# A change to a kernel

A Trainium2 kernel in raw Bass. Each change is traced through the code before it is run; then its result is given, and at the end why.

## The inputs

From the reference program:

~~~python
kernel_name = 'mk_gnn_resnorm_d2_gnn_r64_2a4d6d'
~~~

The reference program's inputs, by name, type and shape:

~~~text
x: float32 [512, 512]
src: int32 [16384]
dst: int32 [16384]
edge_attr_8: float32 [16384, 8]
edge_type_2: int32 [16384]
L0_gnn_Wq: float32 [512, 512]
L0_gnn_bq: float32 [512]
L0_gnn_Wk: float32 [512, 512]
L0_gnn_bk: float32 [512]
L0_gnn_Wv: float32 [512, 512]
L0_gnn_bv: float32 [512]
L0_gnn_Wo: float32 [512, 512]
L0_gnn_bo: float32 [512]
L0_gnn_ln1_g: float32 [512]
L0_gnn_ln1_b: float32 [512]
L0_gnn_ln2_g: float32 [512]
L0_gnn_ln2_b: float32 [512]
L0_gnn_W1: float32 [512, 1024]
L0_gnn_b1: float32 [1024]
L0_gnn_W2: float32 [1024, 512]
L0_gnn_b2: float32 [512]
L1_gnn_basis1: float32 [30, 512, 512]
L1_gnn_att1: float32 [2, 30]
L1_gnn_gate_w1: float32 [2, 512, 1]
L1_gnn_root1: float32 [512, 512]
L1_gnn_bias1: float32 [512]
L1_gnn_basis2: float32 [30, 512, 512]
L1_gnn_att2: float32 [2, 30]
L1_gnn_gate_w2: float32 [2, 512, 1]
L1_gnn_root2: float32 [512, 512]
L1_gnn_bias2: float32 [512]
~~~

## The kernel

This version passes the check below. Parts that the changes do not touch are left out, as marked.

~~~python
from contextlib import ExitStack
import concourse.bass as bass
from concourse import mybir
F32, BF16, F16 = mybir.dt.float32, mybir.dt.bfloat16, mybir.dt.float16
I32, U32 = mybir.dt.int32, mybir.dt.uint32
ALU = mybir.AluOpType
ACT = mybir.ActivationFunctionType
AX = mybir.AxisListType.X
RMAX = bass.bass_isa.ReduceOp.max
P = 128
N = 512
C = 512
# ... lines 13 to 20 stand in the diff
EC = EDGES // P
# ... lines 22 to 32 stand in the diff
RHS_W = UW * BIN
GROUPS = 4
BP = GROUPS * BASES
TILE_ROWS = 4
TILES = C // GROUPS // TILE_ROWS
RING = 4
NO_EDGE = 2.0 ** 100
# ... lines 40 to 46 stand in the diff
    return start, end - step + 1, step
def build(nc, x, src, dst, etype, attr, cols, rows, wq, wk, wv, wo, w1, w2, basis, att, gates, roots, out):
    edge_rows = nc.dram_tensor("edge_rows", (NS * P, FIELDS), F32).ap()
    w_rows = nc.dram_tensor("w_rows", (2, TYPES * GROUPS, P, C), F32).ap()
    ctx = ExitStack()
    with ctx:
        def sb(name, shape, dt=F32):
            return ctx.enter_context(nc.sbuf_tensor(name, shape, dt))
        def sem(name):
            return ctx.enter_context(nc.semaphore(name))
        dense = sb("dense", [P, NC * NM * N])
        mats = dense[:, :].rearrange("p (c a r) -> p c a r", c=NC, a=NM)
        qk = sb("qk", [P, 2 * H * N])
        q_t = qk[:, 0:H * N].rearrange("p (h n) -> p h n", h=H)
        k_t, heads_t = (qk[:, a * N:(a + NC) * N].rearrange("p (c n) -> p c n", c=NC) for a in (H, H + NC))
        v1 = sb("v1", [P, NC, H // 2, 3, D])
        x0 = sb("x0", [P, NC, C])
        ring = sb("ring", [P, RING, TILE_ROWS * C])
        wrows = sb("wrows", [P, 2, 2, C])
        pool_mem = sb("pool_mem", [P, 7200])
# ... lines 67 to 80 stand in the diff
        colv = sb("colv", [P, 4 * 6 + 8])
        bq_scaled = sb("bq_scaled", [P, NC])
        stats = sb("stats", [P, NC, 6])
        mv = sb("mv", [P, NC, 2])
        rstd = sb("rstd", [P, NC])
# ... lines 86 to 92 stand in the diff
            for s in shape:
                n *= s
            size = n * (2 if dt in (BF16, F16) else 4) // 4
            v = base[:, start:start + size]
            v = v if dt == F32 else v.bitcast(dt)
            if len(shape) == 2:
                v = v.rearrange("p (a b) -> p a b", a=shape[0])
# ... lines 100 to 111 stand in the diff
        attr_sb, at = carve(pool_mem, at, [EC, H])
# ... lines 113 to 143 stand in the diff
        none_t, none = probs, ring[:, 3, :].rearrange("p (c n) -> p c n", c=NC)
        row4 = wrows[:, :, :, :].rearrange("p a b n -> p (a b) n")
        wo_sb = ring[:, 0, :].rearrange("p (c n) -> p c n", c=NC)
        w1_sb = ring[:, 1:3, :].rearrange("p a n -> p (a n)").rearrange("p (c n) -> p c n", c=NC)
        w2_sb, root_a, w_a = mats[:, :, 0:2], mats[:, :, 2], mats[:, :, 3:5]
        w_b, root_b = mats[:, :, 5:7], mats[:, :, 7]
        z2, z2_t, x1 = q_t[:, 0:4], q_t[:, 4:8], k_t
        h1_t = exps[:, :, :, :].rearrange("p a c n -> p (a c) n")
        msgs, (junk, at) = exps, carve(pool_mem, H * N, [2, N])
# ... lines 153 to 177 stand in the diff
        score_mm, max_ready, exp_done = sem("score_mm"), sem("max_ready"), sem("exp_done")
        exp_mm, prob_done, value_mm, head_done = (sem(n) for n in (
            "exp_mm", "prob_done", "value_mm", "head_done"))
        late_in, wo_in, w1_in, w2_in = sem("late_in"), sem("wo_in"), sem("w1_in"), sem("w2_in")
        wa_in, wb_in = sem("wa_in"), sem("wb_in")
        x1_mm, gates_in = sem("x1_mm"), sem("gates_in")
        z2_ready, z2_mm, z2_ev = sem("z2_ready"), sem("z2_mm"), sem("z2_ev")
        h1_mm, h1_ev, x2_mm = sem("h1_mm"), sem("h1_ev"), sem("x2_mm")
        y_ready, y_mm, y_ev = sem("y_ready"), sem("y_mm"), sem("y_ev")
        gate_ready, gate_ev = sem("gate_ready"), sem("gate_ev")
# ... lines 188 to 198 stand in the diff
            for layer in range(2):
                rows_of = basis[layer].rearrange("b (g i) o -> (b g) (i o)", g=GROUPS)
                to = w_rows[layer].rearrange("g (m j) o -> g m j o", j=TILE_ROWS)
                def load_tiles(m):
                    for k in range(RING):
                        sp.wait_ge(basis_mm, m + (layer * TILES + k + 1))
                        sp.dma_start(ring[0:BP, k, :], rows_of[:, bass.ds((m + k) * (TILE_ROWS * C), TILE_ROWS * C)])\
                          .then_inc(basis_in[k], 16)
                def store_rows(m):
                    for half in range(2):
                        sp.wait_ge(basis_ev, m + (layer * TILES + 2 * half + 2 + EV0))
                        for j in range(TILE_ROWS):
                            sp.dma_start(to[:, bass.ds(m + 2 * half, 2), j, :],
                                         wrows[32 * j:32 * j + TYPES * GROUPS, half, :, :]).then_inc(w_out[half], 16)
# ... lines 213 to 226 left out
            for layer, (w_to, root_to, w_done) in enumerate(((w_a, root_a, wa_in), (w_b, root_b, wb_in))):
                sp.wait_ge(prob_done, (5, 8)[layer] * NC)
                for c in range(NC):
                    sp.dma_start(w_to[:, c], w_rows[layer].rearrange("(t c) p n -> p c t n", t=TYPES)[:, c]).then_inc(w_done, 16)
                sp.dma_start(root_to, roots[layer].rearrange("(c p) n -> p c n", p=P)).then_inc(w_done, 16)
            sp.wait_ge(head_done, H)
            sp.dma_start(gate_rows, gates.unsqueeze(0).to_broadcast([P, 2 * TYPES, C])).then_inc(gates_in, 16)
            for c in range(NC):
                sp.wait_ge(out_ready, c + 1)
                sp.dma_start(out[c * P:(c + 1) * P, :], g1_out[:, c, :]).then_inc(out_done, 16)
            sp.wait_ge(out_done, 16 * NC)
        @block.gpsimd
        def _(pool):
            pool.iota(iota_bin[:, :], [[1, NBIN]], base=0, channel_multiplier=0,
# ... lines 241 to 247 stand in the diff
                               pattern=[[-1, P]], channel_multiplier=1).then_inc(consts, 1)
# ... lines 249 to 271 stand in the diff
                pool.tensor_copy(stage_idx[:, half, :], edge_idx[:, bass.ds(j, 8)]).then_inc(staged, 1)
                pool.tensor_copy(stage_row[:, half, :, :], fields[:, bass.ds(j, 8), :]).then_inc(staged, 1)
                pool.wait_ge(staged, n)
                pool.sem_inc(stage_go, 1)
                for k in range(8):
                    pool.indirect_dma_start(
                        out=edge_rows, out_offset=bass.IndirectOffsetOnAxis(ap=stage_idx[:, half, k:k + 1], axis=0),
# ... lines 279 to 303 stand in the diff
            act.sem_inc(basis_ev, EV0)
            def roots_of_variance(n):
                for c in range(NC):
                    act.wait_ge(var_ready, NC * n + c + 1)
                    act.activation(rstd[:, c:c + 1], rstd[:, c:c + 1], ACT.Sqrt).then_inc(std_ready, 1)
            def basis_rows(half, n, turn):
                if turn is not None:
                    act.wait_ge(w_out[half], turn)
# ... lines 312 to 317 stand in the diff
            for c in range(NC):
                act.activation(z_t[:, c, :], ps[:, c, :], ACT.Identity, scale=colv[:, c:c + 1],
# ... lines 320 to 345 stand in the diff
            for k in range(STEPS):
                h, r = divmod(k, NC)
                act.wait_ge(max_ready, k + 1)
                if h >= 2:
                    act.wait_ge(exp_mm, NC * (h - 1))
                act.activation(exps[:, h % 2, r, :], ps[:, r, :], ACT.Exp, scale=-1.0,
                               bias=neg_max[:, h, r:r + 1]).then_inc(exp_done, 1)
            roots_of_variance(1)
            act.wait_ge(z2_mm, NC)
            for c in range(NC):
                act.activation(z2_t[:, c, :], ps[:, c, :], ACT.Identity, scale=colv[:, 16 + c:17 + c],
                               bias=colv[:, 20 + c:21 + c]).then_inc(z2_ev, 1)
# ... lines 358 to 361 left out
            for layer in range(2):
                to, done, ev = ((y_t, y_mm, y_ev), (g1_t, g1_mm, g1_ev))[layer]
# ... lines 364 to 366 left out
                act.wait_ge(gate_ready, layer + 1)
                act.activation(gate[:, :, :], gate_dot[:, :, :], ACT.Sigmoid).then_inc(gate_ev, 1)
                act.wait_ge(gate_ev, layer + 1)
                for g in range(TYPES * NC):
                    t, c = divmod(g, NC)
                    act.wait_ge(msg_mm, TYPES * NC * layer + g + 1)
                    act.activation(msgs[:, t, c, :], ps[:, 4 + c, :], ACT.Copy,
                                   scale=gate[:, c, t:t + 1]).then_inc(msg_ev, 1)
            roots_of_variance(3)
        @block.vector
        def _(dve):
            count = [0]
            def step(ins):
# ... lines 380 to 386 stand in the diff
            step(dve.tensor_tensor(onehot_bin, bin_f.unsqueeze(1).to_broadcast([P, NBIN, EC]),
                                   iota_bin[:, :].unsqueeze(2).to_broadcast([P, NBIN, EC]), ALU.is_equal))
            flat_oh = onehot_bin.rearrange("p b e -> p (b e)")
# ... lines 390 to 392 left out
            step(dve.memset(bin_base[:, 0:1], 0.0))
            step(dve.tensor_copy(bin_cum[:, 1:NBIN + 1], running[:, :, EC - 1:EC].rearrange("p b e -> p (b e)")))
            dve.tensor_tensor(bin_cnt[:, :], bin_cum[:, 1:NBIN + 1], bin_cum[:, 0:NBIN], ALU.subtract).then_inc(cnt_ready, 1)
# ... lines 396 to 422 stand in the diff
                    step(dve.reciprocal(rstd[:, c:c + 1], rstd[:, c:c + 1]))
                    dve.tensor_scalar(to[:, c, :], v[:, c, :], mv[:, c, 0:1], rstd[:, c:c + 1], ALU.subtract, ALU.mult)\
                       .then_inc(ready, 1)
                for c in range(NC):
                    arrive(c)
                    step(dve.bn_stats(stats[:, c, :], v[:, c, :]))
                    step(dve.bn_aggr(mv[:, c, :], stats[:, c, :]))
                    dve.tensor_scalar(rstd[:, c:c + 1], mv[:, c, 1:2], EPS, None, ALU.add).then_inc(var_ready, 1)
# ... lines 431 to 474 stand in the diff
            dve.sem_inc(slot_added, ADDED0)
# ... lines 476 to 490 stand in the diff
                dve.tensor_scalar(none_t[:, c, :], none_t[:, c, :], 0.0, NO_EDGE, ALU.is_equal, ALU.mult).then_inc(none_ready, 1)
            def largest(k):
                h, r = divmod(k, NC)
                dve.wait_ge(score_mm, k + 1)
                dve.tensor_tensor_reduce(out=ps[:, r, :], in0=ps[:, r, :], in1=none[:, r, :], scale=1.0, scalar=NO_EDGE,
                                         op0=ALU.add, op1=ALU.min, accum_out=neg_max[:, h, r:r + 1]).then_inc(max_ready, 1)
            def prob(k):
                h, c = divmod(k, NC)
                dve.wait_ge(exp_mm, k + 1)
                if h >= 1:
# ... lines 501 to 521 stand in the diff
                    step(dve.tensor_tensor(x0[:, k - STEPS, :], x0[:, k - STEPS, :], row4[:, 0, :], ALU.add))
            def bring_x1(c):
                dve.wait_ge(x1_mm, c + 1)
# ... lines 525 to 534 left out
            def gate_dots(layer, v, c):
                for t in range(TYPES):
                    ins = dve.tensor_tensor_reduce(out=junk[:, t, :], in0=v[:, c, :], in1=gate_rows[:, TYPES * layer + t, :],
                                                   scale=1.0, scalar=0.0, op0=ALU.mult, op1=ALU.add,
# ... lines 539 to 562 left out
        def _(pe):
            mm = nc.tensor.matmul
            def transpose_rows(v, r, bank, ready, done):
                pe.wait_ge(ready, r + 1)
                for c in range(NC):
                    last = nc.tensor.transpose(ps[:, bank + c, r * P:(r + 1) * P], v[:, r, c * P:(c + 1) * P], ident[:, :])
                last.then_inc(done, 1)
            def product(bank, pairs, done=None, start=True, stop=True):
                for i, (l, r) in enumerate(pairs):
                    last = mm(ps[:, bank, :], l, r, start=start and i == 0, stop=stop and i == len(pairs) - 1)
                if done is not None:
                    last.then_inc(done, 1)
            def then_transposes(make, v, bank, ready, done):
                for n in range(NC):
                    make(n)
                    if n >= 1:
                        transpose_rows(v, n - 1, bank, ready, done)
                transpose_rows(v, NC - 1, bank, ready, done)
            def basis_tile(layer, k, n, turn):
# ... lines 582 to 632 stand in the diff
                transpose_rows(none_t, r, 0, none_ready, none_mm)
            pe.wait_ge(basis_ev, 2 * TILES + EV0)
            def scores(k):
# ... lines 636 to 640 left out
                mm(ps[:, r, :], q_t[:, h, r * P:(r + 1) * P], k_t[:, h // 2, :], start=True, stop=True).then_inc(score_mm, 1)
            def transpose_exps(k):
# ... lines 643 to 646 left out
                for r in range(NC):
                    last = nc.tensor.transpose(ps[:, 4 + k % 2, r * P:(r + 1) * P], exps[:, h % 2, r, c * P:(c + 1) * P],
# ... lines 649 to 730 left out
~~~

## The check

Each version is built for the chip and then run in the instruction-level simulator with its race detector on. The run must end, and the outputs must be finite and agree with the reference within bounds. A version can fail by a data race, a semaphore race, a deadlock, NaN or inf, wrong values, a read of memory that it has not written, or a refusal by the build. The simulator fills memory that was never written with NaN and refuses most reads of bytes that still belong to an earlier tile.

## Change 1, to the kernel above

~~~diff
--- before.py
+++ after.py
@@ -13,8 +13,6 @@
 NC = C // P
 H = 8
 D = C // H
-SLOT_TURN = 16
-TILED = 128
 HID = 1024
 NH = HID // P
 EDGES = 16384
@@ -22,11 +20,17 @@
 TYPES = 2
 BASES = 30
 EPS = 1e-5
+QKV_BANKS = (0, 1, 2, 3, 6, 7)
 SCALE = 1.0 / 8.0
 BIN = 16
 NBIN = N // BIN
-NS = 160
-FIELDS = 12
+GROUP = 2 * P
+NS = 192
+PAIRS = NS // 2
+FIELDS = 15
+FIRST_SLOTS = 16
+FIRST = 24
+SLOT_TURN, TILED = 16, 32
 NM = H + TYPES
 UW = 3 * H + TYPES
 HI_W, LO_W = NM * BIN, H * BIN
@@ -40,7 +44,7 @@
 TINY = 1e-37
 STEPS = H * NC
 EXP_LAG, VALUE_LAG = 5, 7
-ADDED0, MM0, TILE0, EV0 = 2, 4, RING, 2
+ADDED0, MM0, TILE0, EV0 = 4, 4, RING, 2
 COLS = ["L0_gnn_ln1_g", "L0_gnn_ln1_b", "L0_gnn_bq", "L0_gnn_bk", "L0_gnn_ln2_g", "L0_gnn_ln2_b", "L0_gnn_b1"]
 ROWS = ["L0_gnn_bv", "L0_gnn_bo", "L0_gnn_b2", "L1_gnn_bias1", "L1_gnn_bias2"]
 def span(start, end, step):
@@ -67,14 +71,13 @@
         stage_idx = sb("stage_idx", [P, 2, 8], U32)
         stage_row = sb("stage_row", [P, 2, 8, FIELDS])
         ident = sb("ident", [P, P])
-        ident_b = sb("ident_b", [P, P], BF16)
         tri = sb("tri", [P, P])
         ones = sb("ones", [P, P])
-        zero_blk = sb("att_blk", [P, 2, 32])
+        att_blk = sb("att_blk", [P, 2, 32])
         iota_node = sb("iota_node", [P, N], F16)
-        iota_bin = sb("iota_bin", [P, NBIN])
-        iota_src = sb("iota_src", [P, BIN])
-        iota_slot = sb("iota_slot", [1, NS])
+        iota_bin = sb("iota_bin", [P, NBIN], F16)
+        iota_src = sb("iota_src", [P, BIN], BF16)
+        iota_pair = sb("iota_pair", [1, PAIRS])
         group_diff = sb("group_diff", [P, TYPES, GROUPS], I32)
         group_mask = sb("group_mask", [P, TYPES, GROUPS])
         att_sb = sb("att_sb", [BP, 2, TYPES])
@@ -86,7 +89,7 @@
         neg_max = sb("neg_max", [P, H, NC])
         gate_dot = sb("gate_dot", [P, NC, TYPES])
         gate = sb("gate", [P, NC, TYPES])
-        slot_off = sb("slot_off", [1, NS], I32)
+        pair_off = sb("pair_off", [1, PAIRS], I32)
         ps = ctx.enter_context(nc.psum_tensor("ps", [P, 8, 512], F32))
         def carve(base, start, shape, dt=F32):
             n = 1
@@ -100,12 +103,24 @@
             elif len(shape) == 3:
                 v = v.rearrange("p (a b c) -> p a b c", a=shape[0], b=shape[1])
             return v, start + size
-        onehot_bin, at = carve(dense, 0, [NBIN, EC])
-        running, at = carve(dense, at, [NBIN, EC])
+        onehot_bin, at = carve(dense, 0, [NBIN, EC], F16)
+        running, at = carve(dense, at, [NBIN, EC], F16)
+        places, at = carve(dense, at, [NBIN, EC])
         wqkv, at = carve(dense, at, [3, NC, C])
         z, at = carve(dense, at, [NC, C])
         z_t, at = carve(dense, at, [NC, N])
-        bv_row = dense[:, at:at + C]
+        bv_row, at = carve(dense, at, [C])
+        weight_f, at = carve(dense, at, [EC, H])
+        bin_cum, at = carve(dense, at, [NBIN + 1])
+        bin_base, at = carve(dense, at, [NBIN + 1])
+        bin_cnt, at = carve(dense, at, [NBIN])
+        bin_pairs_i, at = carve(dense, at, [NBIN], I32)
+        bin_pairs_s, at = carve(dense, at, [NBIN], I32)
+        bin_pairs, at = carve(dense, at, [NBIN])
+        bin_off, at = carve(dense, at, [NBIN])
+        bias_max, at = carve(dense, at, [H])
+        bias_top, at = carve(dense, at, [H])
+        assert at <= NC * NM * N
         src_i, at = carve(pool_mem, 0, [EC], I32)
         dst_i, at = carve(pool_mem, at, [EC], I32)
         typ_i, at = carve(pool_mem, at, [EC], I32)
@@ -113,31 +128,21 @@
         fields, at = carve(pool_mem, at, [EC, FIELDS])
         src_lo, at = carve(pool_mem, at, [EC], I32)
         src_hi, at = carve(pool_mem, at, [EC], I32)
-        bin_f, at = carve(pool_mem, at, [EC])
+        bin_f, at = carve(pool_mem, at, [EC], F16)
         pos, at = carve(pool_mem, at, [EC])
         pos_i, at = carve(pool_mem, at, [EC], I32)
         pos_lo, at = carve(pool_mem, at, [EC], I32)
         pos_hi, at = carve(pool_mem, at, [EC], I32)
         edge_idx, at = carve(pool_mem, at, [EC], U32)
-        filler = pool_mem[:, at:at + NS * FIELDS].rearrange("p (s f) -> p s f", f=FIELDS)
-        assert at + NS * FIELDS <= 7200
-        sort_mem = wrows[:, :, :, :].rearrange("p a b n -> p (a b n)")
-        bin_cum, at = sort_mem[:, 0:NBIN + 1], NBIN + 1
-        bin_base, at = sort_mem[:, at:at + NBIN + 1], at + NBIN + 1
-        bin_cnt, at = carve(sort_mem, at, [NBIN])
-        bin_slots_i, at = carve(sort_mem, at, [NBIN], I32)
-        bin_slots_s, at = carve(sort_mem, at, [NBIN], I32)
-        bin_slots, at = carve(sort_mem, at, [NBIN])
-        bin_off, at = carve(sort_mem, at, [NBIN])
-        bias_max, at = carve(sort_mem, at, [H])
-        bias_top, at = carve(sort_mem, at, [H])
+        filler, at = carve(pool_mem, at, [NS // 2, FIELDS])
+        fields_b = fields.rearrange("p e f -> p (e f)").bitcast(BF16).rearrange("p (e f) -> p e f", e=EC)
+        assert at <= 7200
         edges, at = carve(pool_mem, 0, [NS + 2, FIELDS])
-        factors, at = carve(pool_mem, at, [NS, UW], BF16)
+        edges_b = edges.rearrange("p s f -> p (s f)").bitcast(BF16).rearrange("p (s f) -> p s f", s=NS + 2)
+        targets, at = carve(pool_mem, at, [4, N], BF16)
+        rhs, at = carve(pool_mem, at, [4, RHS_W], BF16)
         in_bin, at = carve(pool_mem, at, [NS, BIN], BF16)
-        targets, at_t = carve(pool_mem, at, [4, N], BF16)
-        rhs, at_r = carve(pool_mem, at_t, [4, RHS_W], BF16)
-        weight_f, _ = carve(pool_mem, at, [NS, H])
-        assert at_r <= 7200 and at + NS * H <= 7200
+        assert at <= 7200
         exps, at = carve(pool_mem, 0, [2, NC, N])
         probs, at = carve(pool_mem, at, [NC, N])
         inv_sum, at = carve(pool_mem, at, [N])
@@ -153,25 +158,26 @@
         gate_rows, at = carve(pool_mem, at, [2 * TYPES, C])
         y, y_t, g1_out, g1_t = z2, z2_t, x1, heads_t
         assert at <= 7200
-        edges_in, attr_in, x_in, small_in = sem("edges_in"), sem("attr_in"), sem("x_in"), sem("small_in")
+        src_in, edges_in, attr_in, x_in, small_in = sem("src_in"), sem("edges_in"), sem("attr_in"), sem("x_in"), sem("small_in")
         wqkv_in = sem("wqkv_in")
         consts, bin_const = sem("consts"), sem("bin_const")
-        filled, fill_done = sem("filled"), sem("fill_done")
+        filled, fill_done, pool_done = sem("filled"), sem("fill_done"), sem("pool_done")
         dve_done = sem("dve_done")
         att_ready = sem("att_ready")
         basis_in = [sem(f"basis_in{i}") for i in range(RING)]
         basis_mm, basis_ev = sem("basis_mm"), sem("basis_ev")
         w_out = [sem(f"w_out{i}") for i in range(2)]
-        pmax_ready, top_ready = sem("pmax_ready"), sem("top_ready")
+        pmax_ready, top_ready, weight_ready = sem("pmax_ready"), sem("top_ready"), sem("weight_ready")
         bins_read, bq_ready = sem("bins_read"), sem("bq_ready")
-        cnt_ready, cnt_mm, idx_ready = sem("cnt_ready"), sem("cnt_mm"), sem("idx_ready")
+        cnt_ready, cnt_mm, idx_ready, fields_ready = sem("cnt_ready"), sem("cnt_mm"), sem("idx_ready"), sem("fields_ready")
+        src_lo_ready, dve_fields = sem("src_lo_ready"), sem("dve_fields")
         staged, stage_go = sem("staged"), sem("stage_go")
         scattered = [sem(f"scattered{i}") for i in range(2)]
         sorted_in = sem("sorted_in")
         var_ready, std_ready = sem("var_ready"), sem("std_ready")
         z_ready, z_mm, z_ev = sem("z_ready"), sem("z_mm"), sem("z_ev")
         qk_mm, qk_ev, v_mm, v_ev = sem("qk_mm"), sem("qk_ev"), sem("v_mm"), sem("v_ev")
-        w_exp, factor_ready = sem("w_exp"), sem("factor_ready")
+        in_bin_ready = sem("in_bin_ready")
         target_ready = sem("target_ready")
         rhs_ready, slot_mm, slot_added = sem("rhs_ready"), sem("slot_mm"), sem("slot_added")
         none_ready, none_mm, none_ev = sem("none_ready"), sem("none_mm"), sem("none_ev")
@@ -188,11 +194,24 @@
         msg_mm, msg_ev, agg_mm = sem("msg_mm"), sem("msg_ev"), sem("agg_mm")
         g1_ready, g1_mm, g1_ev = sem("g1_ready"), sem("g1_mm"), sem("g1_ev")
         out_ready, out_done = sem("out_ready"), sem("out_done")
-        n_consts = 11
+        n_consts, early_consts = 11, 6
+        def edge_fields(eng, e, done, base):
+            hi, types, mid, lo = (fields_b[:, e, 4 + a:4 + b] for a, b in (
+                (0, H), (H, H + TYPES), (H + TYPES, 2 * H + TYPES), (2 * H + TYPES, UW)))
+            eng.tensor_copy(fields[:, e, 0:1].rearrange("p e f -> p (e f)"), dst_i[:, e]).then_inc(done, 1)
+            eng.tensor_copy(fields[:, e, 1:2].rearrange("p e f -> p (e f)"), src_lo[:, e]).then_inc(done, 1)
+            first, second = (types[:, :, t:t + 1].rearrange("p e f -> p (e f)") for t in range(TYPES))
+            eng.tensor_scalar(first, typ_i[:, e], 0.0, None, ALU.is_equal).then_inc(done, 1)
+            eng.tensor_tensor(mid, weight_f[:, e], hi, ALU.subtract).then_inc(done, 1)
+            eng.wait_ge(done, base + 4)
+            eng.tensor_scalar(second, first, -1.0, 1.0, ALU.mult, ALU.add).then_inc(done, 1)
+            eng.tensor_tensor(weight_f[:, e], weight_f[:, e], hi, ALU.subtract).then_inc(done, 1)
+            eng.wait_ge(done, base + 6)
+            eng.tensor_tensor(lo, weight_f[:, e], mid, ALU.subtract).then_inc(fields_ready, 1)
         block = ctx.enter_context(nc.Block())
         @block.sync
         def _(sp):
-            sp.dma_start(src_i, src).then_inc(edges_in, 16)
+            sp.dma_start(src_i, src).then_inc(src_in, 16)
             sp.dma_start(attr_sb, attr).then_inc(attr_in, 16)
             sp.dma_start(dst_i, dst).then_inc(edges_in, 16)
             sp.dma_start(typ_i, etype).then_inc(edges_in, 16)
@@ -241,7 +260,9 @@
                       allow_small_or_imprecise_dtypes=True).then_inc(bin_const, 1)
             pool.memset(ones[:, :], 1.0).then_inc(consts, 1)
             pool.memset(ident[:, :], 0.0).then_inc(consts, 1)
-            pool.wait_ge(consts, 2)
+            pool.iota(group_diff[:, :, :], [[0, TYPES], [-1, GROUPS]], base=0, channel_multiplier=1).then_inc(consts, 1)
+            pool.memset(att_blk[:, :, :], 0.0).then_inc(consts, 1)
+            pool.wait_ge(consts, 4)
             pool.affine_select(out=tri[:, :], in_=ones[:, :], compare_op=ALU.is_gt, fill=0.0, base=0,
                                pattern=[[1, P]], channel_multiplier=-1).then_inc(consts, 1)
             pool.affine_select(out=ident[:, :], in_=ident[:, :], compare_op=ALU.not_equal, fill=1.0, base=0,
@@ -249,23 +270,28 @@
             pool.memset(filler, 0.0).then_inc(filled, 1)
             pool.wait_ge(filled, 1)
             pool.memset(filler[:, :, 1:2], -1.0).then_inc(filled, 1)
-            pool.memset(filler[:, :, 4:FIELDS], -80.0).then_inc(filled, 1)
-            pool.wait_ge(filled, 3)
-            pool.dma_start(edge_rows.rearrange("(p s) f -> p s f", s=NS), filler).then_inc(fill_done, 16)
+            pool.wait_ge(filled, 2)
+            for half in range(2):
+                pool.dma_start(edge_rows.rearrange("(k p s) f -> k p s f", k=2, p=P)[half], filler).then_inc(fill_done, 16)
+            pool.wait_ge(pmax_ready, 1)
+            pool.partition_all_reduce(bias_top, bias_max, P, RMAX).then_inc(pool_done, 1)
+            pool.wait_ge(pool_done, 1)
+            pool.tensor_scalar(bias_top, bias_top, -1.0, None, ALU.mult).then_inc(top_ready, 1)
+            pool.wait_ge(edges_in, 32)
+            pool.wait_ge(src_lo_ready, 1)
+            pool.wait_ge(weight_ready, H + 1)
+            edge_fields(pool, slice(0, FIRST), pool_done, 1)
             pool.iota(iota_node[:, :], [[1, N]], base=0, channel_multiplier=0,
                       allow_small_or_imprecise_dtypes=True).then_inc(consts, 1)
             pool.iota(iota_src[:, :], [[1, BIN]], base=0, channel_multiplier=0,
                       allow_small_or_imprecise_dtypes=True).then_inc(consts, 1)
-            pool.iota(iota_slot[:, :], [[1, NS]], base=0, channel_multiplier=0,
+            pool.iota(iota_pair[:, :], [[1, PAIRS]], base=0, channel_multiplier=0,
                       allow_small_or_imprecise_dtypes=True).then_inc(consts, 1)
-            pool.iota(group_diff[:, :, :], [[0, TYPES], [-1, GROUPS]], base=0, channel_multiplier=1).then_inc(consts, 1)
-            pool.memset(zero_blk[:, :, :], 0.0).then_inc(consts, 1)
             pool.memset(q_t, 0.0).then_inc(consts, 1)
             pool.memset(v1[:, :, :, 1, :], 1.0).then_inc(consts, 1)
-            pool.wait_ge(pmax_ready, 1)
-            pool.partition_all_reduce(bias_top[:, :], bias_max[:, :], P, RMAX).then_inc(top_ready, 1)
             pool.wait_ge(idx_ready, 1)
-            pool.wait_ge(fill_done, 16)
+            pool.wait_ge(fill_done, 32)
+            pool.wait_ge(fields_ready, 1)
             def scatter(j, half, turn, n):
                 if turn is not None:
                     pool.wait_ge(scattered[half], turn)
@@ -279,25 +305,33 @@
                         in_=stage_row[:, half, k, :], in_offset=None).then_inc(scattered[half], 16)
             for half in range(2):
                 scatter(8 * half, half, None, 2 * half + 2)
-            with pool.Fori(*span(16, EC, 16)) as j:
+            scatter(16, 0, 8 * 16, 6)
+            pool.wait_ge(idx_ready, 2)
+            pool.wait_ge(fields_ready, 2)
+            scatter(24, 1, 8 * 16, 8)
+            with pool.Fori(*span(32, EC, 16)) as j:
                 for half in range(2):
                     scatter(j + 8 * half, half, j * 8, j // 4 + (2 * half + 2))
             for i in range(2):
                 pool.wait_ge(scattered[i], EC // 2 * 16)
             pool.dma_start(edges[:, 0:NS, :], edge_rows.rearrange("(p s) f -> p s f", s=NS)).then_inc(sorted_in, 16)
-            pool.wait_ge(factor_ready, 1)
-            with pool.Fori(*span(0, NS, 4)) as s:
-                for k in range(4):
-                    pool.wait_ge(slot_mm, s + (k + 1))
-                    pool.tensor_tensor(
-                        rhs[:, k, :].rearrange("p (a r) -> p a r", r=BIN),
-                        factors[:, bass.ds(s + k, 1), :].rearrange("p s a -> p (s a)").unsqueeze(2).to_broadcast([P, UW, BIN]),
-                        in_bin[:, bass.ds(s + k, 1), :].to_broadcast([P, UW, BIN]), ALU.mult).then_inc(rhs_ready, 1)
+            def rhs_slots(start, end):
+                with pool.Fori(*span(start, end, 4)) as s:
+                    for k in range(4):
+                        pool.wait_ge(slot_mm, s + (k + 1))
+                        factors = edges_b[:, bass.ds(s + k, 1), 4:4 + UW].rearrange("p s a -> p (s a)")
+                        pool.tensor_tensor(
+                            rhs[:, k, :].rearrange("p (a r) -> p a r", r=BIN), factors.unsqueeze(2).to_broadcast([P, UW, BIN]),
+                            in_bin[:, bass.ds(s + k, 1), :].to_broadcast([P, UW, BIN]), ALU.mult).then_inc(rhs_ready, 1)
+            pool.wait_ge(in_bin_ready, 1)
+            rhs_slots(0, FIRST_SLOTS)
+            pool.wait_ge(in_bin_ready, 2)
+            rhs_slots(FIRST_SLOTS, NS)
         @block.scalar
         def _(act):
-            act.dma_start(x0[:, :, :], x.rearrange("(c p) n -> p c n", p=P)).then_inc(x_in, 16)
             act.dma_start(att_sb[:, :, :], att).then_inc(small_in, 16)
             act.dma_start(colv[:, :], cols).then_inc(small_in, 16)
+            act.dma_start(x0[:, :, :], x.rearrange("(c p) n -> p c n", p=P)).then_inc(x_in, 16)
             act.dma_start(bv_row, rows[0:1, :].to_broadcast([P, C])).then_inc(small_in, 16)
             for i, w in enumerate((wq, wk, wv)):
                 act.dma_start(wqkv[:, i], w.rearrange("(c p) n -> p c n", p=P)).then_inc(wqkv_in, 16)
@@ -312,6 +346,15 @@
                 for k in range(2):
                     act.wait_ge(basis_mm, n + (k + 1 + TILE0))
                     act.activation(wrows[:, half, k, :], ps[:, 4 + k, :], ACT.Copy).then_inc(basis_ev, 1)
+            act.wait_ge(attr_in, 16)
+            act.wait_ge(top_ready, 1)
+            for h in range(H):
+                act.activation(weight_f[:, :, h:h + 1], attr_sb[:, :, h:h + 1], ACT.Exp,
+                               bias=bias_top[:, h:h + 1]).then_inc(weight_ready, 1)
+            act.wait_ge(weight_ready, H)
+            act.activation(fields_b[:, :, 4:4 + H], weight_f, ACT.Copy).then_inc(weight_ready, 1)
+            for half in range(2):
+                basis_rows(half, 2 * half, None)
             roots_of_variance(0)
             act.wait_ge(small_in, 48)
             act.wait_ge(z_mm, NC)
@@ -320,26 +363,23 @@
                                bias=colv[:, 4 + c:5 + c]).then_inc(z_ev, 1)
             act.wait_ge(bq_ready, 1)
             act.wait_ge(consts, n_consts)
-            for g in range(2 * NC):
+            for g in range(3 * NC):
                 kind, m = divmod(g, NC)
-                act.wait_ge(qk_mm, g + 1)
+                bank = QKV_BANKS[g % len(QKV_BANKS)]
+                if kind < 2:
+                    act.wait_ge(qk_mm, g + 1)
                 if kind == 0:
                     for e in range(2):
                         own = slice(D * e, D * e + D)
-                        act.activation(q_t[own, 2 * m + e, :], ps[own, 4 + m, :], ACT.Identity, scale=-SCALE,
+                        act.activation(q_t[own, 2 * m + e, :], ps[own, bank, :], ACT.Identity, scale=-SCALE,
                                        bias=bq_scaled[own, m:m + 1]).then_inc(qk_ev, 1)
-                else:
-                    act.activation(k_t[:, m, :], ps[:, m, :], ACT.Identity, bias=colv[:, 12 + m:13 + m]).then_inc(qk_ev, 1)
-            for half in range(2):
-                basis_rows(half, 2 * half, None)
-            with act.Fori(*span(4, TILES, 4)) as m:
+                elif kind == 1:
+                    act.activation(k_t[:, m, :], ps[:, bank, :], ACT.Identity, bias=colv[:, 12 + m:13 + m]).then_inc(qk_ev, 1)
+                n = RING + 2 * g
+                basis_rows(g % 2, n, 64 * (n // RING))
+            with act.Fori(*span(TILES - RING, 2 * TILES, 4)) as m:
                 for half in range(2):
                     basis_rows(half, m + 2 * half, m * 16)
-            act.wait_ge(sorted_in, 16)
-            act.activation(weight_f, edges[:, 0:NS, 4:FIELDS], ACT.Exp).then_inc(w_exp, 1)
-            with act.Fori(*span(0, TILES, 4)) as m:
-                for half in range(2):
-                    basis_rows(half, m + (TILES + 2 * half), m * 16 + TILES * 16)
             for c in range(NC):
                 act.wait_ge(none_mm, NC)
                 act.activation(none[:, c, :], ps[:, c, :], ACT.Copy).then_inc(none_ev, 1)
@@ -380,7 +420,7 @@
                 count[0] += 1
                 ins.then_inc(dve_done, 1)
                 dve.wait_ge(dve_done, count[0])
-            dve.wait_ge(edges_in, 48)
+            dve.wait_ge(src_in, 16)
             dve.wait_ge(bin_const, 1)
             step(dve.tensor_scalar(src_hi, src_i, 4, None, ALU.logical_shift_right))
             step(dve.tensor_copy(bin_f, src_hi))
@@ -396,27 +436,25 @@
             dve.wait_ge(attr_in, 16)
             dve.tensor_reduce(bias_max[:, :], attr_sb.rearrange("p e h -> p h e"), AX, ALU.max).then_inc(pmax_ready, 1)
             dve.wait_ge(cnt_mm, 1)
-            step(dve.tensor_scalar(bin_slots_i[:, :], ps[:, 7, NBIN:2 * NBIN], float(P - 1), None, ALU.add))
-            step(dve.tensor_scalar(bin_slots_s[:, :], bin_slots_i[:, :], 7, None, ALU.logical_shift_right))
-            step(dve.tensor_copy(bin_slots[:, :], bin_slots_s[:, :]))
-            step(dve.tensor_tensor_scan(bin_base[:, 1:NBIN + 1], bin_slots[:, :], bin_slots[:, :], 0.0, ALU.add, ALU.max))
-            step(dve.scalar_tensor_tensor(bin_off[:, :], bin_base[:, 0:NBIN], float(P), ps[:, 7, 0:NBIN], ALU.mult, ALU.add))
+            step(dve.tensor_scalar(bin_pairs_i[:, :], ps[:, 7, NBIN:2 * NBIN], float(GROUP - 1), None, ALU.add))
+            step(dve.tensor_scalar(bin_pairs_s[:, :], bin_pairs_i[:, :], 8, None, ALU.logical_shift_right))
+            step(dve.tensor_copy(bin_pairs[:, :], bin_pairs_s[:, :]))
+            step(dve.tensor_tensor_scan(bin_base[:, 1:NBIN + 1], bin_pairs[:, :], bin_pairs[:, :], 0.0, ALU.add, ALU.max))
+            step(dve.scalar_tensor_tensor(bin_off[:, :], bin_base[:, 0:NBIN], float(GROUP), ps[:, 7, 0:NBIN], ALU.mult, ALU.add))
             dve.sem_inc(bins_read, 1)
             step(dve.scalar_tensor_tensor(bin_off[:, :], bin_off[:, :], -1.0, bin_cum[:, 0:NBIN], ALU.add, ALU.subtract))
-            step(dve.tensor_tensor(running, running, bin_off[:, :].unsqueeze(2).to_broadcast([P, NBIN, EC]), ALU.add))
-            step(dve.tensor_tensor(running, running, onehot_bin, ALU.mult))
-            step(dve.tensor_reduce(pos, running.rearrange("p b e -> p e b"), AX, ALU.add))
-            step(dve.tensor_copy(pos_i, pos))
-            step(dve.tensor_scalar(pos_lo, pos_i, P - 1, None, ALU.bitwise_and))
-            step(dve.tensor_scalar(pos_hi, pos_i, 7, None, ALU.logical_shift_right))
-            step(dve.scalar_tensor_tensor(edge_idx, pos_lo, float(NS), pos_hi, ALU.mult, ALU.add))
-            step(dve.tensor_scalar(src_lo, src_i, BIN - 1, None, ALU.bitwise_and))
-            for f, v in ((0, dst_i), (1, src_lo), (2, typ_i)):
-                step(dve.tensor_copy(fields[:, :, f:f + 1].rearrange("p e f -> p (e f)"), v))
-            step(dve.memset(fields[:, :, 3:4], 0.0))
-            dve.wait_ge(top_ready, 1)
-            dve.tensor_tensor(fields[:, :, 4:FIELDS], attr_sb, bias_top[:, :].unsqueeze(1).to_broadcast([P, EC, H]),
-                              ALU.subtract).then_inc(idx_ready, 1)
+            def edge_places(e, n):
+                here = places[:, :, 0:n]
+                step(dve.tensor_tensor(here, running[:, :, e], bin_off.unsqueeze(2).to_broadcast([P, NBIN, n]), ALU.add))
+                step(dve.tensor_tensor(here, here, onehot_bin[:, :, e], ALU.mult))
+                step(dve.tensor_reduce(pos[:, e], here.rearrange("p b e -> p e b"), AX, ALU.add))
+                step(dve.tensor_copy(pos_i[:, e], pos[:, e]))
+                step(dve.tensor_scalar(pos_lo[:, e], pos_i[:, e], P - 1, None, ALU.bitwise_and))
+                step(dve.tensor_scalar(pos_hi[:, e], pos_i[:, e], 7, None, ALU.logical_shift_right))
+                dve.scalar_tensor_tensor(edge_idx[:, e], pos_lo[:, e], float(NS), pos_hi[:, e],
+                                         ALU.mult, ALU.add).then_inc(idx_ready, 1)
+            dve.tensor_scalar(src_lo, src_i, BIN - 1, None, ALU.bitwise_and).then_inc(src_lo_ready, 1)
+            edge_places(slice(0, FIRST), FIRST)
             def norm(n, v, to, ready, arrive):
                 def finish(c):
                     dve.wait_ge(std_ready, NC * n + c + 1)
@@ -431,44 +469,42 @@
                     if c >= 1:
                         finish(c - 1)
                 finish(NC - 1)
-            dve.wait_ge(x_in, 16)
-            norm(0, x0, z, z_ready, lambda c: None)
-            dve.wait_ge(consts, n_consts)
+            dve.wait_ge(consts, early_consts)
             step(dve.tensor_scalar(group_diff[:, :, :], group_diff[:, :, :], GROUPS - 1, None, ALU.bitwise_and))
             step(dve.tensor_scalar(group_mask[:, :, :], group_diff[:, :, :], 0.0, None, ALU.is_equal))
             dve.wait_ge(small_in, 48)
             for layer in range(2):
                 dve.tensor_tensor(
-                    zero_blk[0:BP, layer, 0:TYPES * GROUPS].rearrange("p (t g) -> p t g", t=TYPES), group_mask[0:BP, :, :],
+                    att_blk[0:BP, layer, 0:TYPES * GROUPS].rearrange("p (t g) -> p t g", t=TYPES), group_mask[0:BP, :, :],
                     att_sb[:, layer, :].unsqueeze(2).to_broadcast([BP, TYPES, GROUPS]), ALU.mult).then_inc(att_ready, 1)
-            step(dve.tensor_copy(ident_b[:, :], ident[:, :]))
             dve.tensor_scalar(bq_scaled[:, :], colv[:, 8:12], -SCALE, None, ALU.mult).then_inc(bq_ready, 1)
-            cmp = dense[0:1, 0:NS * NBIN].rearrange("p (s b) -> p s b", b=NBIN)
-            step(dve.tensor_tensor(cmp, bin_base[0:1, 0:NBIN].unsqueeze(1).to_broadcast([1, NS, NBIN]),
-                                   iota_slot[:, :].unsqueeze(2).to_broadcast([1, NS, NBIN]), ALU.is_le))
-            slot_f = dense[0:1, NS * NBIN:NS * NBIN + NS]
-            step(dve.tensor_reduce(slot_f, cmp, AX, ALU.add))
-            step(dve.tensor_scalar(slot_off[:, :], slot_f, -1.0, float(BIN), ALU.add, ALU.mult))
+            dve.wait_ge(x_in, 16)
+            norm(0, x0, z, z_ready, lambda c: None)
+            edge_places(slice(FIRST, EC), EC - FIRST)
+            dve.wait_ge(edges_in, 32)
+            dve.wait_ge(src_lo_ready, 1)
+            dve.wait_ge(weight_ready, H + 1)
+            edge_fields(dve, slice(FIRST, EC), dve_fields, 0)
+            dve.wait_ge(consts, n_consts)
+            cmp = dense[0:1, 0:PAIRS * NBIN].rearrange("p (s b) -> p s b", b=NBIN)
+            dve.wait_ge(idx_ready, 2)
+            step(dve.tensor_tensor(cmp, bin_base[0:1, 0:NBIN].unsqueeze(1).to_broadcast([1, PAIRS, NBIN]),
+                                   iota_pair[:, :].unsqueeze(2).to_broadcast([1, PAIRS, NBIN]), ALU.is_le))
+            pair_f = dense[0:1, PAIRS * NBIN:PAIRS * NBIN + PAIRS]
+            step(dve.tensor_reduce(pair_f, cmp, AX, ALU.add))
+            step(dve.tensor_scalar(pair_off[:, :], pair_f, -1.0, float(BIN), ALU.add, ALU.mult))
             for c in range(NC):
                 dve.wait_ge(v_mm, c + 1)
-                dve.tensor_tensor(v1[:, c, :, 0:3:2, :], ps[:, 4 + c, :].rearrange("p (m e d) -> p m e d", e=2, d=D),
+                dve.tensor_tensor(v1[:, c, :, 0:3:2, :], ps[:, QKV_BANKS[(2 * NC + c) % len(QKV_BANKS)], :].rearrange("p (m e d) -> p m e d", e=2, d=D),
                                   bv_row.rearrange("p (m e d) -> p m e d", e=2, d=D), ALU.add).then_inc(v_ev, 1)
             dve.wait_ge(v_ev, NC)
             step(dve.memset(dense[:, :], 0.0))
             dve.wait_ge(sorted_in, 16)
             step(dve.memset(edges[:, NS:NS + 2, :], 0.0))
-            hi, mid, lo = (factors[:, :, a:a + H] for a in (0, H + TYPES, 2 * H + TYPES))
-            step(dve.tensor_tensor(in_bin, edges[:, 0:NS, 1:2].to_broadcast([P, NS, BIN]),
-                                   iota_src[:, :].unsqueeze(1).to_broadcast([P, NS, BIN]), ALU.is_equal))
-            step(dve.tensor_scalar(factors[:, :, H:H + 1], edges[:, 0:NS, 2:3], 0.0, None, ALU.is_equal))
-            step(dve.tensor_scalar(factors[:, :, H + 1:H + 2], edges[:, 0:NS, 2:3], 0.0, None, ALU.not_equal))
-            dve.wait_ge(w_exp, 1)
-            step(dve.tensor_copy(hi, weight_f))
-            step(dve.tensor_tensor(weight_f, weight_f, hi, ALU.subtract))
-            step(dve.tensor_copy(mid, weight_f))
-            step(dve.tensor_tensor(weight_f, weight_f, mid, ALU.subtract))
-            dve.tensor_copy(lo, weight_f).then_inc(factor_ready, 1)
-            dve.wait_ge(factor_ready, 1)
+            for start, end in ((0, FIRST_SLOTS), (FIRST_SLOTS, NS)):
+                n = end - start
+                dve.tensor_tensor(in_bin[:, start:end, :], edges[:, start:end, 1:2].to_broadcast([P, n, BIN]),
+                                  iota_src[:, :].unsqueeze(1).to_broadcast([P, n, BIN]), ALU.is_equal).then_inc(in_bin_ready, 1)
             def target(s, k):
                 dve.tensor_scalar(targets[:, k, :], iota_node[:, :], edges[:, bass.ds(s, 1), 0:1].rearrange("p s f -> p (s f)"),
                                   None, ALU.is_equal).then_inc(target_ready, 1)
@@ -476,15 +512,17 @@
             target(0, 0)
             target(1, 1)
             with dve.Fori(*span(0, NS, 8)) as s:
-                for k in range(8):
+                for k in range(0, 8, 2):
                     target(s + (k + 2), (k + 2) % 4)
-                    offset = dve.value_load(slot_off[0:1, bass.ds(s + k, 1)], min_val=0, max_val=N - BIN)
-                    dve.wait_ge(slot_mm, s + (k + 1 + MM0))
+                    target(s + (k + 3), (k + 3) % 4)
+                    offset = dve.value_load(pair_off[0:1, bass.ds(s // 2 + k // 2, 1)], min_val=0, max_val=N - BIN)
+                    dve.wait_ge(slot_mm, s + (k + 2 + MM0))
                     dve.wait_ge(slot_added, s + (k + ADDED0))
                     to = mats.rearrange("p c a r -> p (c a) r")[:, :, bass.ds(offset, BIN)]\
                         .rearrange("p (b a) r -> p b a r", b=2)
-                    got = ps[:, 2 * (k % 2):2 * (k % 2) + 2, 0:2 * HI_W].rearrange("p b (a r) -> p b a r", r=BIN)
-                    dve.tensor_tensor(to, got, to, ALU.add).then_inc(slot_added, 1)
+                    bank = k % 4
+                    got = ps[:, bank:bank + 2, 0:2 * HI_W].rearrange("p b (a r) -> p b a r", r=BIN)
+                    dve.tensor_tensor(to, got, to, ALU.add).then_inc(slot_added, 2)
             dve.wait_ge(slot_added, NS + ADDED0)
             for c in range(NC):
                 step(dve.tensor_tensor(none_t[:, c, :], mats[:, c, H, :], mats[:, c, H + 1, :], ALU.add))
@@ -501,21 +539,23 @@
                     dve.wait_ge(value_mm, k + 1 - NC)
                 dve.tensor_tensor(probs[:, c, :], ps[:, 4 + k % 2, :], mats[:, c, h, :], ALU.mult).then_inc(prob_done, 1)
             def head_out(h):
-                o, e = ps[:, 6 + h % 2, :], h % 2
-                mine, others = slice(D * e, D * e + D), slice(D * (1 - e), D * (1 - e) + D)
-                dve.wait_ge(value_mm, NC * (h + 1))
-                step(dve.tensor_scalar(inv_sum[mine], o[others], TINY, None, ALU.max))
-                step(dve.reciprocal(inv_sum[mine], inv_sum[mine]))
-                dve.tensor_tensor(heads_t[mine, h // 2, :], o[mine], inv_sum[mine], ALU.mult).then_inc(head_done, 1)
-                dve.wait_ge(head_done, h + 1)
+                halves = [(slice(D * e, D * e + D), slice(D * (1 - e), D * (1 - e) + D)) for e in range(2)]
+                for e, (mine, others) in enumerate(halves):
+                    dve.wait_ge(value_mm, NC * (h + e + 1))
+                    step(dve.tensor_scalar(inv_sum[mine], ps[others, 6 + e, :], TINY, None, ALU.max))
+                step(dve.reciprocal(inv_sum, inv_sum))
+                for e, (mine, others) in enumerate(halves):
+                    dve.tensor_tensor(heads_t[mine, h // 2, :], ps[mine, 6 + e, :], inv_sum[mine],
+                                      ALU.mult).then_inc(head_done, 1)
+                dve.wait_ge(head_done, h + 2)
             dve.wait_ge(none_ev, NC)
             for k in range(STEPS + VALUE_LAG + 1):
                 if k < STEPS:
                     largest(k)
                 if 0 <= k - EXP_LAG < STEPS:
                     prob(k - EXP_LAG)
-                if k - VALUE_LAG > 0 and (k - VALUE_LAG) % NC == 0:
-                    head_out((k - VALUE_LAG) // NC - 1)
+                if k - VALUE_LAG > 0 and (k - VALUE_LAG) % (2 * NC) == 0:
+                    head_out((k - VALUE_LAG) // NC - 2)
                 if k == STEPS:
                     dve.wait_ge(late_in, 16)
                 if STEPS <= k < STEPS + NC:
@@ -582,51 +622,65 @@
                 pe.wait_ge(basis_in[k], turn)
                 pe.wait_ge(basis_ev, n + 1)
                 for j in range(TILE_ROWS):
-                    last = mm(ps[32 * j:32 * j + 32, 4 + k % 2, :], zero_blk[0:BP, layer, :],
+                    last = mm(ps[32 * j:32 * j + 32, 4 + k % 2, :], att_blk[0:BP, layer, :],
                               ring[0:BP, k, j * C:(j + 1) * C], start=True, stop=True)
                 last.then_inc(basis_mm, 1)
             pe.sem_inc(basis_mm, TILE0)
             pe.sem_inc(slot_mm, MM0)
-            pe.wait_ge(consts, n_consts)
+            pe.wait_ge(consts, early_consts)
             pe.wait_ge(cnt_ready, 1)
             mm(ps[:, 7, 0:NBIN], tri[:, :], bin_cnt[:, :], start=True, stop=True)
             mm(ps[:, 7, NBIN:2 * NBIN], ones[:, :], bin_cnt[:, :], start=True, stop=True).then_inc(cnt_mm, 1)
+            pe.wait_ge(att_ready, 2)
+            for n in range(RING):
+                basis_tile(0, n, n, 16)
             for r in range(NC):
                 transpose_rows(z, r, 0, z_ready, z_mm)
             pe.wait_ge(wqkv_in, 48)
             pe.wait_ge(z_ev, NC)
             pe.wait_ge(bins_read, 1)
-            for g in range(2 * NC):
+            for g in range(3 * NC):
                 kind, m = divmod(g, NC)
-                product((4, 0)[kind] + m, [(wqkv[:, kind, c, m * P:(m + 1) * P], z_t[:, c, :]) for c in range(NC)], qk_mm)
-            for n in range(NC):
-                pe.wait_ge(qk_ev, 2 * (n + 1))
-                product(4 + n, [(z_t[:, c, n * P:(n + 1) * P], wqkv[:, 2, c, :]) for c in range(NC)], v_mm)
-            pe.wait_ge(v_ev, 2)
-            pe.wait_ge(att_ready, 2)
-            with pe.Fori(*span(0, TILES, RING)) as m:
+                bank = QKV_BANKS[g % len(QKV_BANKS)]
+                if g >= len(QKV_BANKS):
+                    f = g - len(QKV_BANKS)
+                    pe.wait_ge(qk_ev, 2 * (f + 1) if f < NC else NC + f + 1)
+                own = slice(m * P, (m + 1) * P)
+                if kind < 2:
+                    product(bank, [(wqkv[:, kind, c, own], z_t[:, c, :]) for c in range(NC)], qk_mm)
+                else:
+                    product(bank, [(z_t[:, c, own], wqkv[:, 2, c, :]) for c in range(NC)], v_mm)
+                for n in range(RING + 2 * g, RING + 2 * g + 2):
+                    basis_tile(0, n % RING, n, 16 * (n // RING + 1))
+            for n in range(TILES - RING, TILES):
+                basis_tile(0, n % RING, n, 16 * (n // RING + 1))
+            with pe.Fori(*span(TILES, 2 * TILES - TILED // RING, RING)) as m:
                 for k in range(RING):
-                    basis_tile(0, k, m + k, m * (16 // RING) + 16)
+                    basis_tile(1, k, m + k, m * (16 // RING) + 16)
+            pe.wait_ge(qk_ev, 3 * NC)
+            pe.wait_ge(v_ev, NC)
             def slot(s, k):
                 pe.wait_ge(target_ready, s + (k + 1))
                 pe.wait_ge(rhs_ready, s + (k + 1))
-                pe.wait_ge(slot_added, s + (k + 1))
+                if k % 2 == 0:
+                    pe.wait_ge(slot_added, s + (k + 2))
                 for c in range(NC):
-                    o = ps[:, 2 * (k % 2) + c // 2, HI_W * (c % 2):HI_W * (c % 2) + HI_W]
+                    bank = k // 2 % 2 * 2 + c // 2
+                    o = ps[:, bank, HI_W * (c % 2):HI_W * (c % 2) + HI_W]
                     t = targets[:, k % 4, c * P:(c + 1) * P]
-                    mm(o, t, rhs[:, k % 4, 0:HI_W], start=True, stop=False)
+                    mm(o, t, rhs[:, k % 4, 0:HI_W], start=k % 2 == 0, stop=False)
                     mm(o[:, 0:LO_W], t, rhs[:, k % 4, HI_W:HI_W + LO_W], start=False, stop=False)
-                    last = mm(o[:, 0:LO_W], t, rhs[:, k % 4, HI_W + LO_W:RHS_W], start=False, stop=True)
+                    last = mm(o[:, 0:LO_W], t, rhs[:, k % 4, HI_W + LO_W:RHS_W], start=False, stop=k % 2 == 1)
                 last.then_inc(slot_mm, 1)
             with pe.Fori(*span(0, TILED, SLOT_TURN)) as s:
                 for k in range(SLOT_TURN):
                     slot(s, k)
                     if k % 4 == 3:
                         t = k // 4
-                        m = s // (SLOT_TURN // RING) + t
-                        basis_tile(1, t, m + TILES, s + (TILES * 16 // RING + 16))
-            with pe.Fori(*span(TILED, NS, 4)) as s:
-                for k in range(4):
+                        first = 2 * TILES - TILED // RING
+                        basis_tile(1, t, s // (SLOT_TURN // RING) + (first + t), s + (first * 16 // RING + 16))
+            with pe.Fori(*span(TILED, NS, 8)) as s:
+                for k in range(8):
                     slot(s, k)
             pe.wait_ge(slot_added, NS + ADDED0)
             for r in range(NC):
~~~

### Trace

1. Hunks in order.
 - Constants: NS 192, PAIRS 96, FIELDS 15, FIRST 24, TILED 32, ADDED0 4, QKV_BANKS.
 - Tiles: `ident_b` removed, `att_blk`, `iota_pair`, `pair_off`; `iota_bin` becomes F16 and `iota_src` BF16.
 - Carves: sort scratch moves from `wrows` to `dense`; `fields_b`, `edges_b` are bf16 views.
 - Semaphores: `src_in`, `pool_done`, `weight_ready`, `fields_ready`, `src_lo_ready`, `dve_fields`, `in_bin_ready`.
 - `edge_fields` runs on Pool and on Vector.
 - Pool: consts order, filler in two DMAs, scatter prologue, `rhs_slots`.
 - Scalar: weights exponentiated before the sort, basis rows interleaved with QKV.
 - Vector: places split in two parts, slots added in pairs, head pairs.
 - PE: QKV over six banks, 8 tiled slots' worth of basis, slot pairs accumulated in PSUM.

2. Space. `dense`: 2048+2048+4096+6144+2048+2048+512+1024 = 19968 words, plus 33+33+5·32+16 = 242, giving 20210 of 20480. `pool_mem` sort stage: 384+1024+1920+256+64+640+1440 = 5728. Slot stage: 2910+1024+832+1536 = 6302. Both are under 7200. The separate tiles shrink on balance.

3. Are record bytes complete? bf16 indices 4..29 fill words 2..14, and FIELDS is 15. hi 0..7 comes from Scalar, types from `first` and `second`, mid and lo from the rest. The filler zeroes all and sets word 1 to -1. The view (k p s) is 2·128·96 = 24576 = NS·P rows, and `fill_done` 32 covers both DMAs. Closed.

4. Const counts. ones, ident, group_diff, att_blk make 4, then tri and ident make 6 = `early_consts`. iota_node, iota_src, iota_pair, q_t, v1 make 11. These match.

5. Scatter counts. `staged` is 2, 4, 6, 8 and then j=32 gives 8+2 = 10. Turns are 8·16 = 128, then 32·8 = 256. Entries 16..23 lie inside FIRST = 24, and entry 24 on waits `idx_ready` 2. Index readiness closes.

6. Basis. PE issues tiles 0..3, then 4+2g for g = 0..11 up to 27, then 28..31, then layer 1 from 32 to 55, then 56..63 inside 32 slots. Ring turns at 56: 224+16 = 240; at s=16: 256. Scalar's `w_out` turn at n=4 is 64, at n=26 it is 384, and the loop at m=28 uses 448. Tile 4 needs `basis_ev` 5 = 2+3 evacuated, supplied before `roots_of_variance(0)`. The final wait is 64+2. No cycle appears.

7. QKV banks. g=6 reuses bank 0 and waits `qk_ev` 2 (both halves of q group 0); g=10 has f=4 and waits 9; g=11 waits 10. Values sit in banks 2, 3, 6, 7, and Vector uses the same formula. Basis tiles stay in 4 and 5. Bank 7's old counts are covered by `bins_read`.

8. Slot handshake. PE pair at k=4 waits `slot_added` 6 = 4+2, so the first pair has left banks 0 and 1. Vector waits `slot_mm` s+k+2+4. The target at k=2 writes index 0 for slot 4 after slots 0 and 1 finished. Last target index is 184+6+3 = 193, inside NS+2. Final `slot_added` is 192+4. Synchronisation holds.

9. Slot arithmetic. Does a start flag disturb a neighbour? For slot 0, `start=k % 2 == 0` is true for c=0 (bank 0, columns 0..159) and again for c=1 (bank 0, columns 160..319). The Trainium skill's PSUM page states that such a matmul clears the written bits of the whole 2 KiB bank in the quadrants written. So c=1 clears c=0's bits. Slot 1 then runs c=0 with `start=False`: columns 0..159 have clear bits and are overwritten. Slot 0's contribution for c=0 is lost, and likewise for c=2 in bank 1. The previous code finished each group before the next start, and so lost nothing. On the stated bit rules this gives finite wrong sums at the end of the run.

10. Who meets the wait on `fields_ready`? Pool's `edge_fields(pool, slice(0, FIRST), pool_done, 1)` ends in `.then_inc(fields_ready, 1)`. Vector's `edge_fields(dve, slice(FIRST, EC), dve_fields, 0)` ends in the same increment on the same semaphore. Pool then has `pool.wait_ge(fields_ready, 1)`, meant for its own part, before copying `fields[:, bass.ds(j, 8), :]` into `stage_row`.
 Vector's part is gated by `edges_in` 32, `src_lo_ready` 1, `weight_ready` 9, its own steps and `norm`. None of these follows Pool's part; the consts it waits on before that stop at 6, which Pool issues earlier. So the two increments are unordered, and either can raise the count to 1.

11. Does anything else close Pool's own completion? Between lie iotas and memsets with `consts` increments, but Pool does not wait on them. `idx_ready` 1 comes from Vector's first `edge_places`. `fill_done` belongs to earlier DMAs. `wait_ge(pool_done, 7)` inside covers the operations before the last, not `lo`. The GPSIMD page states that consecutive Pool instructions are no barrier between the cores and that completion gates only what waits on the semaphore. The later wait at 2 is sound, because both increments are then needed; the wait at 1 is ambiguous.

12. Remaining places. `cmp` overwrites onehot/running only after `idx_ready` 2. `head_out` at k=15 waits `value_mm` 8; the PE value waits are left out, so reuse of banks 6 and 7 rests on unseen lines. `in_bin` is sliced 0..16 and 16..192, and Pool waits 1 and 2 accordingly. `wrows` no longer holds sort data.

13. Ranking. Two faults stand. The ambiguous count of step 10 would be met while the scatters begin and does not depend on values. The cleared bits of step 9 would surface only when outputs are compared. The forecast is that the race detector reports the wait on `fields_ready` first, with wrong values as the alternative.

Verdict before the run: it fails with a semaphore race (chance of passing: 8 in 100).

### Result

The version failed with a semaphore race.

~~~text
SemaphoreRace: DVE (I-1209) increments semaphore 129:fields_ready from 1 to 2 and is not ordered after Pool (I-350)'s wait for it >= 1, which can be met by Pool (I-341) (incremented it to 1) and also by this update: on hardware the wait may pass after either.
~~~

## Trying a fix

Step 10: Pool (I-350) waits for `fields_ready` >= 1, which Pool (I-341) or DVE (I-1209) can supply. Each part needs its own count: `done` reaches 8 on `pool_done`, 7 on `dve_fields`. Step 9's bit clearing is separate; the start flag belongs only to each bank's first matmul.

~~~diff
--- before.py
+++ after.py
@@ -170,5 +170,5 @@
         pmax_ready, top_ready, weight_ready = sem("pmax_ready"), sem("top_ready"), sem("weight_ready")
         bins_read, bq_ready = sem("bins_read"), sem("bq_ready")
-        cnt_ready, cnt_mm, idx_ready, fields_ready = sem("cnt_ready"), sem("cnt_mm"), sem("idx_ready"), sem("fields_ready")
+        cnt_ready, cnt_mm, idx_ready = sem("cnt_ready"), sem("cnt_mm"), sem("idx_ready")
         src_lo_ready, dve_fields = sem("src_lo_ready"), sem("dve_fields")
         staged, stage_go = sem("staged"), sem("stage_go")
@@ -208,5 +208,5 @@
             eng.tensor_tensor(weight_f[:, e], weight_f[:, e], hi, ALU.subtract).then_inc(done, 1)
             eng.wait_ge(done, base + 6)
-            eng.tensor_tensor(lo, weight_f[:, e], mid, ALU.subtract).then_inc(fields_ready, 1)
+            eng.tensor_tensor(lo, weight_f[:, e], mid, ALU.subtract).then_inc(done, 1)
         block = ctx.enter_context(nc.Block())
         @block.sync
@@ -292,5 +292,5 @@
             pool.wait_ge(idx_ready, 1)
             pool.wait_ge(fill_done, 32)
-            pool.wait_ge(fields_ready, 1)
+            pool.wait_ge(pool_done, 8)
             def scatter(j, half, turn, n):
                 if turn is not None:
@@ -308,5 +308,5 @@
             scatter(16, 0, 8 * 16, 6)
             pool.wait_ge(idx_ready, 2)
-            pool.wait_ge(fields_ready, 2)
+            pool.wait_ge(dve_fields, 7)
             scatter(24, 1, 8 * 16, 8)
             with pool.Fori(*span(32, EC, 16)) as j:
@@ -669,5 +669,5 @@
                     o = ps[:, bank, HI_W * (c % 2):HI_W * (c % 2) + HI_W]
                     t = targets[:, k % 4, c * P:(c + 1) * P]
-                    mm(o, t, rhs[:, k % 4, 0:HI_W], start=k % 2 == 0, stop=False)
+                    mm(o, t, rhs[:, k % 4, 0:HI_W], start=k % 2 == 0 and c % 2 == 0, stop=False)
                     mm(o[:, 0:LO_W], t, rhs[:, k % 4, HI_W:HI_W + LO_W], start=False, stop=False)
                     last = mm(o[:, 0:LO_W], t, rhs[:, k % 4, HI_W + LO_W:RHS_W], start=False, stop=k % 2 == 1)
~~~

`pool_done` ends at 1 + 7 and `dve_fields` at 7, each raised by one engine, so neither wait can be met by the other part. With one start per bank and pair, `c=1` finds clear bits and overwrites, and the odd slot adds in all columns. The counts close. The remaining risk is a later fault hidden by this stop, chiefly around the left-out value waits on banks 6 and 7. A pass is likely. Chance of passing: 80 in 100.

The patched version stopped with an error in the simulator.

~~~text
RuntimeError: I-2212: start=False matmul into ps outside an open accumulation group in that PSUM bank (none started, already stopped, or the data belongs to another group): missing start=True?
~~~

### A second try, on top of the first

The run shows that the `fields_ready` race is gone. The first patch fell short in the slot sums. Its shared start flag suited the written bits, but the simulator also wants the `start=False` matmuls here inside an open group. With one start per bank, `c=1` has no start of its own at k=0, and at k=1 it follows the `stop=True` of `c=0`. The message says that I-2212 met one of these; its number does not tell which. Change 1 set this off by leaving two groups in one bank across a pair. A repair has to finish one column half before the next starts. So the odd turn runs both slots for each `c`: start on the first matmul, stop on the sixth. Both slots' buffers then free together, so `slot_mm` rises by 2 per pair.

~~~diff
--- before.py
+++ after.py
@@ -665,12 +665,14 @@
                 if k % 2 == 0:
                     pe.wait_ge(slot_added, s + (k + 2))
+                    return
                 for c in range(NC):
                     bank = k // 2 % 2 * 2 + c // 2
                     o = ps[:, bank, HI_W * (c % 2):HI_W * (c % 2) + HI_W]
-                    t = targets[:, k % 4, c * P:(c + 1) * P]
-                    mm(o, t, rhs[:, k % 4, 0:HI_W], start=k % 2 == 0 and c % 2 == 0, stop=False)
-                    mm(o[:, 0:LO_W], t, rhs[:, k % 4, HI_W:HI_W + LO_W], start=False, stop=False)
-                    last = mm(o[:, 0:LO_W], t, rhs[:, k % 4, HI_W + LO_W:RHS_W], start=False, stop=k % 2 == 1)
-                last.then_inc(slot_mm, 1)
+                    for i in (k - 1, k):
+                        t = targets[:, i % 4, c * P:(c + 1) * P]
+                        mm(o, t, rhs[:, i % 4, 0:HI_W], start=i < k, stop=False)
+                        mm(o[:, 0:LO_W], t, rhs[:, i % 4, HI_W:HI_W + LO_W], start=False, stop=False)
+                        last = mm(o[:, 0:LO_W], t, rhs[:, i % 4, HI_W + LO_W:RHS_W], start=False, stop=i == k)
+                last.then_inc(slot_mm, 2)
             with pe.Fori(*span(0, TILED, SLOT_TURN)) as s:
                 for k in range(SLOT_TURN):
~~~

Each half is complete before its neighbour's start clears the bits, and its data stays. Pool needs only slots up to four back before it refills a buffer, and Vector has issued both targets of a pair before it waits for that pair, so increments of 2 deadlock nothing; the final count stays 192 + 4. What remains is a fault beyond the slot loop, in the paired `head_out` against left-out PE waits. Chance of passing: 85 in 100.

The patched version passed the check.

The run confirms, in the simulator only, not on a chip, that both faults are gone. Separate counts cure the race. Whole groups per `c` cure the cleared bits, but hold the even slot's matmuls until the odd slot's operands are ready, so that overlap is given up. "A repair has to finish one column half before the next starts" is too strong: by the written bits the first try's single start per bank was already enough.

## Why change 1 failed

The deciding rule is the one in the message: a wait must not be satisfiable by an update that is ordered after neither the wait nor the increments it counted. Before the change Vector wrote all the fields, and its one increment of `idx_ready` announced them.

A second pair of rules bears on the slot loop; of the two, only the simulator's own was reported by a run. By the Trainium skill's PSUM page, a start clears the bits of the whole bank over the quadrants written, so two column groups in one bank cannot both start while one still has to accumulate. The simulator besides refuses a `start=False` matmul when no group is open in the bank or the data belongs to another group. The old code ran each column group from start to stop within one slot and met both rules.

Harm from the race on a chip is unclear. An early pass could put the copy behind an unfinished `lo`, but writer and reader are Pool instructions starting at partition 0, so each core rereads its own partitions. The skill's stated hazard concerns different cores.

The trace in hindsight. The forecast of a failure was right, and for the right cause: step 10 decided it. Step 1 is false in "8 tiled slots' worth of basis": `TILED` is 32, so 32 slots carry 8 basis tiles. Step 11 cites the no-barrier warning between cores, which does not cover this pair: both operands start at partition 0. The ambiguous wait it finds is real.

Step 9's second fault follows from the PSUM page. Its effect on the values was never run, since the race stopped the first run. Step 13's claim that this fault would surface only when outputs are compared is unsupported: change 1 has the same `start=False` matmul of `c=1` after the stop of `c=0` at k=1 as the first try, and the simulator may refuse it before any output is compared. The first try's start flag respected the written bits but left the stop flags per column group: at k=1 `c=0` stops and `c=1` then accumulates without a start. That may be I-2212. The patched version gives each column group its own start and stop. Step 12's remark on banks 6 and 7 rests on left-out lines; the patched version passed with them as they are.

To carry over. When work that one engine signalled is split over two engines, check for each wait on a shared semaphore that every increment it does not count is ordered after the wait or after the increments that it counts. When accumulation is stretched over two slots in a shared PSUM bank, check every start flag between them, and every stop flag with it.
